# A change to a kernel

A Trainium2 kernel in raw Bass. Each change is traced through the code before it is run; then its result is given, and at the end why.

## The inputs

From the reference program:

~~~python
kernel_name = 'mk_gnn_preln_d4_gnn_r32_cd4fd2'
~~~

The reference program's inputs, by name, type and shape:

~~~text
x: float32 [3125, 64]
src: int32 [53125]
dst: int32 [53125]
edge_attr_64: float32 [53125, 64]
edge_weight: float32 [53125]
L1_gnn_W: float32 [64, 64]
L1_gnn_b: float32 [64]
L2_gnn_W_self: float32 [64, 64]
L2_gnn_W_neigh: float32 [64, 64]
L3_gnn_msg_W1: float32 [192, 128]
L3_gnn_msg_b1: float32 [128]
L3_gnn_msg_W2: float32 [128, 64]
L3_gnn_msg_b2: float32 [64]
L3_gnn_node_W1: float32 [128, 128]
L3_gnn_node_b1: float32 [128]
L3_gnn_node_W2: float32 [128, 64]
L3_gnn_node_b2: float32 [64]
L3_gnn_ln_scale: float32 [64]
L3_gnn_ln_offset: float32 [64]
~~~

## The kernel

This version passes the check below. Parts that the changes do not touch are left out, as marked.

~~~python
from contextlib import ExitStack
import concourse.bass as bass
from concourse import mybir
F32 = mybir.dt.float32
F16 = mybir.dt.float16
BF16 = mybir.dt.bfloat16
I32 = mybir.dt.int32
ALU = mybir.AluOpType
ACT = mybir.ActivationFunctionType
AX = mybir.AxisListType
N = 3125
E = 53125
D = 64
HID = 128
P = 128
NC = -(-N // P)
NPAD = NC * P
LASTN = N - (NC - 1) * P
T = -(-E // P)
FULL = E // P
TAIL = E - FULL * P
G = 4
Q = 4
IT = T // (G * Q)
ROUNDS = -(-NC // 4)
LAST_GROUP = T // G - 1
LAST_EDGES = E - LAST_GROUP * G * P
EPS = 1e-5
W = 128
assert T == G * Q * IT
B = 16
NB = -(-N // B)
WIDE = NB * B
KB = 4
BC = P // B
LASTB = NB - (NC - 1) * BC
KC, KG = 20, 5
THR = 208
def build(nc, x, src, dst, edge_attr, edge_weight, w1, b1, w2s, w2n, mw1, mb1, mw2, mb2,
          nw1, nb1, nw2, nb2, ln_scale, ln_offset, out):
    with ExitStack() as ctx:
        def sb(name, shape, dt=F32):
            return ctx.enter_context(nc.sbuf_tensor(name, shape, dt))
        def sem(name):
            return ctx.enter_context(nc.semaphore(name))
        table = nc.dram_tensor("table", [NPAD, D], F32, kind="Internal").ap()
        pr_table = nc.dram_tensor("pr_table", [NPAD + W, HID], F32, kind="Internal").ap()
        drel_flat = nc.dram_tensor("drel_flat", [T * P], F32, kind="Internal").ap()
        A = sb("A", [P, NC, WIDE], BF16)
        a_words = A[:, :, :].rearrange("p s d -> p (s d)").bitcast(F32)
        carved = {"prep": 0, "l3": 0}
        def carve(phase, n):
            at = carved[phase]
            carved[phase] = at + n
            assert at + n <= NC * WIDE // 2
            return a_words[:, at:at + n]
# ... lines 57 to 68 left out
        first_row = sb("first_row", [1, THR], I32)
        ident = sb("ident", [P, P])
        iota_row = sb("iota_row", [P, P])
        iota_p = sb("iota_p", [P, 1])
        iota_l = sb("iota_l", [P, P], F16)
        iota_r = sb("iota_r", [P, NC * B], F16)
        block_key = sb("block_key", [P, NC * BC])
        chunk_start = sb("chunk_start", [P, NC])
        ones = sb("ones", [P, 1])
        ones_row = sb("ones_row", [1, P])
        neg_half = sb("neg_half", [P, NC])
        w1_sb = sb("w1_sb", [D, D])
        w2_cat = sb("w2_cat", [D, 2 * D])
        w2_t = sb("w2_t", [2 * D, D])
        mw1_r = sb("mw1_r", [D, HID])
        b1_bc = sb("b1_bc", [P, D])
        xs = sb("xs", [P, NC, D])
        cur = sb("cur", [P, NC, D])
        pair = sb("pair", [P, NC * 2 * D])
        acc_mem = sb("acc_mem", [P, NPAD + W])
# ... lines 89 to 92 left out
        dinv0 = sb("dinv0", [P, NC])
        dinv0sq = sb("dinv0sq", [P, NC])
        dinv1 = sb("dinv1", [P, NC])
        rdeg = sb("rdeg", [P, NC])
        idx = sb("idx", [P, Q, G], I32)
        key_r, key_l, dst_c = (pair[:, k * 4 * P:(k + 1) * 4 * P] for k in range(3))
        total = pair[:, NC * D:2 * NC * D].rearrange("p (c d) -> p c d", d=D)
        hop = pair[:, 0:NC * D].rearrange("p (c d) -> p c d", d=D)
        rows1 = pair[:, 0:Q * G * D].rearrange("p (q j d) -> p q j d", q=Q, j=G)
        onehot1 = pair[:, Q * G * D:Q * G * (D + W)].rearrange("p (q j w) -> p q j w", q=Q, j=G)
        turn1 = pair[0:D, Q * G * (D + W):Q * G * (D + W) + P]
        h_nb = pair[:, :].rearrange("p (c d) -> p c d", d=2 * D)
        hs = h_nb[:, :, 0:D]
        nb = h_nb[:, :, D:2 * D]
        acc_h = acc_mem[:, :].bitcast(BF16)
        hot_r = acc_h[:, 0:2 * KB * NC * B].rearrange("p (b k v) -> p b k v", b=2, k=KB)
        hot_l = acc_h[:, 2 * KB * NC * B:2 * KB * (NC * B + P)].rearrange("p (b k v) -> p b k v", b=2, k=KB)
        w_parts = acc_h[:, 2 * KB * (NC * B + P):2 * KB * (NC * B + P) + 4 * P * 4].rearrange("p (t v) -> p t v", v=4)
        x_parts = acc_h[:, 0:NC * 3 * D].rearrange("p (s k d) -> p s k d", k=3, d=D)
        ln_tmp = acc_mem[:, 0:NC * D].rearrange("p (c d) -> p c d", d=D)
        acc_t = acc_mem[0:D, :]
        cur_h = cur[:, :, :].rearrange("p c d -> p (c d)").bitcast(BF16)
        hot_d = cur_h[:, 0:KG * 4 * P].rearrange("p (g k v) -> p g k v", g=KG, k=4)
        chunk_dst = cur[:, :, :].rearrange("p c d -> p (c d)")[:, KG * 2 * P:KG * 2 * P + KC]
        X = carve("l3", Q * G * 2 * D).rearrange("p (q j d) -> p q j d", q=Q, j=G)
        onehot3 = carve("l3", Q * G * W).rearrange("p (q j w) -> p q j w", q=Q, j=G)
        onehot_t = carve("l3", Q * G * P).rearrange("p (q e) -> p q e", q=Q)
        drel_bc = carve("l3", Q * G * P).rearrange("p (q e) -> p q e", q=Q)
        prw = carve("l3", Q * G * HID).rearrange("p (q j h) -> p q j h", q=Q, j=G)
        x_t = carve("l3", 2 * G * P).rearrange("p (r e) -> p r e", r=2)
# ... lines 123 to 140 left out
        big = ctx.enter_context(nc.psum_tensor("big", [P, 4, 512], F32))
        seg = ctx.enter_context(nc.psum_tensor("seg", [P, 4, 512], F32))
        big_nodes = big[:, :, :].rearrange("p a b -> p (a b)")[:, 0:NC * D].rearrange("p (c d) -> p c d", d=D)
        banks = [big[:, b, :] for b in range(4)] + [seg[:, b, :] for b in range(4)]
        ld_edges, ld_x, ld_w, ld_base, ld_l3 = sem("ld_edges"), sem("ld_x"), sem("ld_w"), sem("ld_base"), sem("ld_l3")
        fills = sem("fills")
        pads = sem("pads")
        drel_stored = sem("drel_stored")
        hots_ready = [sem(f"hots_ready{b}") for b in range(2)]
        block_built = [sem(f"block_built{b}") for b in range(2)]
        block_kept = [sem(f"block_kept{b}") for b in range(2)]
        hot_d_ready = [sem(f"hot_d_ready{g}") for g in range(KG)]
        hot_d_used = [sem(f"hot_d_used{g}") for g in range(KG)]
        chunk_dst_step = sem("chunk_dst_step")
        hop_done = [sem(f"hop_done{b}") for b in range(2)]
        hop_kept = [sem(f"hop_kept{b}") for b in range(2)]
        gathered = [sem(f"gathered{q}") for q in range(Q)]
        idx_ready = [sem(f"idx_ready{q}") for q in range(Q)]
        onehot_ready = [sem(f"onehot_ready{q}") for q in range(Q)]
        seg_done = [sem(f"seg_done{q}") for q in range(Q)]
        edges_loaded = [sem(f"edges_loaded{q}") for q in range(Q)]
        drel_loaded = [sem(f"drel_loaded{q}") for q in range(Q)]
# ... lines 163 to 172 left out
        pool_chain = sem("pool_chain")
        table_ready, table_stored = sem("table_ready"), sem("table_stored")
        rstd_in, rstd_out = sem("rstd_in"), sem("rstd_out")
        waits_carried = sem("waits_carried")
        tail_loaded = sem("tail_loaded")
        events = {}
        def ev(name):
            if name not in events:
                events[name] = sem(name)
            return events[name]
        def load_nodes(eng, row, at, n, top):
            _, v = nc.values_load_multi_w_load_instructions(
                row[0:1, bass.ds(at, n)], engines=[eng.engine], min_val=0, max_val=top,
                skip_runtime_bounds_check_because="node or tile numbers, bounded where they were made")
            return v
        block = ctx.enter_context(nc.Block())
        @block.sync
        def _(sp):
# ... lines 191 to 198 left out
            sp.dma_start(base_row[:, 0:FULL], dst[0:FULL * P].rearrange("(a t e) -> a t e", a=1, e=P)[:, :, 0],
                         allow_slow_non_contiguous=True).then_inc(ld_base, 16)
            sp.dma_start(base_row[:, FULL:T], dst[FULL * P:FULL * P + 1].rearrange("(a t) -> a t", a=1)).then_inc(ld_base, 16)
            for a, b in ((w1_sb[:, :], w1), (w2_cat[:, 0:D], w2s), (w2_cat[:, D:2 * D], w2n),
# ... lines 203 to 207 left out
            sp.dma_start(drel_flat[3 * P * P:T * P].rearrange("(p e) -> p e", e=P), flat_t[0:T - 3 * P, 3, :]).then_inc(drel_stored, 16)
            sp.wait_ge(fills, 9)
            sp.dma_start(pr_table[NPAD:NPAD + W, :], ident[:, :]).then_inc(ev("pr_stored"), 16)
            sp.wait_ge(table_ready, 1)
            sp.dma_start(table.rearrange("(c p) d -> p c d", p=P), cur[:, :, :]).then_inc(table_stored, 16)
# ... lines 213 to 229 left out
            def l3_loads(it, q, base, edges):
# ... lines 231 to 243 left out
                for j in range(G):
                    sp.dma_start(prw[:, q, j, :], pr_table[bass.ds(nodes[j], W), :]).then_inc(prw_loaded[q], 16)
            with sp.Fori(0, IT - 1) as it:
                for q in range(Q):
# ... lines 248 to 255 left out
        def _(pool):
            pool.memset(raw_dst[:, 3 * P:4 * P], 1000000).then_inc(pads, 1)
            pool.memset(raw_src[:, 3 * P:4 * P], 0).then_inc(pads, 1)
            pool.memset(raw_w[:, 3 * P:4 * P], 0.0).then_inc(pads, 1)
            pool.memset(xs[:, NC - 1, :], 0.0).then_inc(pads, 1)
            pool.memset(ident[:, :], 0.0).then_inc(pool_chain, 1)
            pool.wait_ge(pool_chain, 1)
            pool.affine_select(out=ident[:, :], in_=ident[:, :], compare_op=ALU.not_equal, fill=1.0,
                               base=0, pattern=[[-1, P]], channel_multiplier=1).then_inc(fills, 1)
            for tile, pattern, per_partition in (
                    (iota_row[:, :], [[1, P]], 0), (iota_p[:, :], [[1, 1]], 1), (iota_l[:, :], [[1, P]], 0),
                    (iota_r[:, :], [[1, NC * B]], 0), (block_key[:, :], [[P, NC * BC]], 0), (chunk_start[:, :], [[P, NC]], 0),
                    (starts, [[B, THR]], 0)):
                pool.iota(tile, pattern, base=0, channel_multiplier=per_partition,
                          allow_small_or_imprecise_dtypes=True).then_inc(fills, 1)
            pool.memset(ones[:, :], 1.0)
            pool.memset(neg_half[:, :], -0.5)
            pool.memset(ones_row[:, :], 1.0).then_inc(fills, 1)
            def powers(k):
                pool.wait_ge(rstd_in, k)
                pool.tensor_tensor(st_b[:, :], st_a[:, :], neg_half[:, :], ALU.pow).then_inc(rstd_out, 1)
            def gathers(g, rows):
                pool.wait_ge(table_stored, 16 * (g + 1))
                with pool.Fori(0, IT) as it:
                    for q in range(Q):
                        pool.wait_ge(idx_ready[q], g * IT + it + 1)
                        pool.wait_ge(seg_done[q], 1 + g * IT + it)
                        pool.sem_inc(waits_carried, 1)
                        for j in range(G):
                            pool.indirect_dma_start(
                                out=rows[:, q, j, 0:D], out_offset=None, in_=table,
                                in_offset=bass.IndirectOffsetOnAxis(ap=idx[:, q, j:j + 1], axis=0)).then_inc(gathered[q], 16)
            pool.wait_ge(fills, 9)
            powers(1)
            pool.wait_ge(ev("keys_ready"), 1)
            pool.wait_ge(ev("ranges_ready"), 1)
            def degree_hots(c):
                first = load_nodes(pool, first_row, c * BC, 1, T)[0]
                for g in range(KG):
                    pool.wait_ge(hot_d_used[g], 1 + c)
                pool.tensor_tensor(chunk_dst, dst_c[:, bass.ds(first, KC)], chunk_start[:, bass.ds(c, 1)].broadcast_to([P, KC]),
                                   ALU.subtract).then_inc(chunk_dst_step, 1)
                pool.wait_ge(chunk_dst_step, 1 + c)
                pool.sem_inc(waits_carried, 1)
                for g in range(KG):
                    for k in range(4):
                        op = pool.tensor_scalar(hot_d[:, g, k, :], iota_row[:, :], chunk_dst[:, 4 * g + k:4 * g + k + 1], None, ALU.is_equal)
                    op.then_inc(hot_d_ready[g], 1)
            with pool.Fori(0, NC) as c:
                degree_hots(c)
            powers(2)
            powers(3)
            powers(4)
            gathers(0, rows1)
            powers(5)
            powers(6)
            gathers(1, X)
            powers(7)
        def copy_idx(act, g, it, q):
            act.wait_ge(seg_done[q], 1 + g * IT + it)
            nc.scalar.copy(idx[:, q, :], src_i[:, bass.ds(it * (Q * G) + q * G, G)]).then_inc(idx_ready[q], 1)
        @block.scalar
        def _(act):
            for free in x_t_ready + hid_ready + msg_ready + block_kept:
                act.sem_inc(free, 1)
            act.wait_ge(ev("keys_ready"), 1)
            act.wait_ge(ev("ranges_ready"), 1)
            act.wait_ge(drel_stored, 32)
            def keep_blocks(c, blocks):
                for j in range(blocks):
                    b = j % 2
                    act.wait_ge(block_built[b], c * (BC // 2) + j // 2 + 2)
                    nc.scalar.copy(A[:, :, bass.ds(c * P + j * B, B)],
                                   big[:, b, 0:NC * B].rearrange("p (s d) -> p s d", d=B)).then_inc(block_kept[b], 1)
            with act.Fori(0, NC - 1) as c:
                keep_blocks(c, BC)
            keep_blocks(NC - 1, LASTB)
            for c in range(NC):
                act.wait_ge(ev("turn1_ps"), c + 1)
                nc.scalar.copy(turn1, seg[0:D, 0, 0:P]).then_inc(ev("turn1_ready"), 1)
            with act.Fori(0, IT) as it:
                for q in range(Q):
                    copy_idx(act, 0, it, q)
            for k in range(ROUNDS):
                n = min(4, NC - 4 * k) * P
                act.wait_ge(ev("turn2_ps"), k + 1)
                if k >= 2:
                    act.wait_ge(ev("turn2_used"), k - 1)
                nc.scalar.copy(turn2_ring[:, k % 2, 0:n], seg[:, k % 2, 0:n]).then_inc(ev("turn2_ready"), 1)
            for k in range(ROUNDS):
                n = min(4, NC - 4 * k) * P
                act.wait_ge(ev("h_ps"), k + 1)
                nc.scalar.copy(h_t[:, 4 * k * P:4 * k * P + n], seg[0:D, k % 4, 0:n]).then_inc(ev("h_t"), 1)
            for k in range(ROUNDS):
                chunks = min(4, NC - 4 * k)
                act.wait_ge(ev("pr_ps"), k + 1)
                nc.scalar.copy(pr_sb[:, 4 * k:4 * k + chunks, :],
                               big[:, k % 4, 0:chunks * HID].rearrange("p (c h) -> p c h", h=HID)).then_inc(ev("pr_copied"), 1)
            act.wait_ge(ev("pr_copied"), ROUNDS)
            act.sem_inc(ev("pr_ready"), 1)
            act.wait_ge(ld_l3, 15 * 16)
            with act.Fori(0, IT) as it:
                for q in range(Q):
                    copy_idx(act, 1, it, q)
                for s in range(Q + 2):
                    if s < Q:
                        r, k = s % 2, it * 2 + s // 2
                        act.wait_ge(transposed[r], k + 1)
                        act.wait_ge(hid_done[r], 1 + k)
                        nc.scalar.copy(x_t[:, r, :], big[:, r, :]).then_inc(x_t_ready[r], 1)
                    if 1 <= s <= Q:
                        r, k = (s - 1) % 2, it * 2 + (s - 1) // 2
# ... lines 368 to 387 left out
        def _(pe):
# ... lines 389 to 405 left out
            pe.wait_ge(ev("ranges_ready"), 1)
            def blocks_and_degrees(c, blocks):
                first = load_nodes(pe, first_row, c * BC, 1, T)[0]
                degree_groups = 0
                for j in range(blocks):
                    b = j % 2
                    use = c * (BC // 2) + j // 2
                    pe.wait_ge(hots_ready[b], use + 1)
                    pe.wait_ge(block_kept[b], use + 1)
                    for k in range(KB):
                        op = nc.tensor.matmul(big[:, b, 0:NC * B], hot_l[:, b, k, :], hot_r[:, b, k, :], start=(k == 0), stop=(k == KB - 1))
                    op.then_inc(block_built[b], 1)
                    while degree_groups < (j + 1) * KG // blocks:
                        g = degree_groups
                        pe.wait_ge(hot_d_ready[g], c + 1)
                        for k in range(4):
                            t = 4 * g + k
                            op = nc.tensor.matmul(seg[:, 0, bass.ds(c * 4, 4)], hot_d[:, g, k, :], w_parts[:, bass.ds(first + t, 1), :],
                                                  start=(t == 0), stop=(t == KC - 1))
                        op.then_inc(hot_d_used[g], 1)
                        degree_groups += 1
            with pe.Fori(0, NC - 1) as c:
                blocks_and_degrees(c, BC)
            blocks_and_degrees(NC - 1, LASTB)
            for b in range(2):
                pe.wait_ge(block_kept[b], 1 + NB // 2)
            pe.sem_inc(ev("degrees_ps"), 1)
            def dense_sums(n):
                pe.wait_ge(ev("parts_ready"), n + 1)
                def chunk(c, b, use, wide=P):
                    pe.wait_ge(hop_kept[b], use)
                    for s in range(NC):
                        at = c * P
                        op = nc.tensor.matmul(seg[0:wide, 2 + b, 0:3 * D], A[:, s, bass.ds(at, wide)], x_parts[:, s, :, :],
                                              start=(s == 0), stop=(s == NC - 1))
                    op.then_inc(hop_done[b], 1)
                with pe.Fori(0, NC // 2) as i:
                    for b in range(2):
                        chunk(2 * i + b, b, 1 + n * (NC // 2 + 1 - b) + i)
                chunk(NC - 1, 0, 1 + n * (NC // 2 + 1) + NC // 2, wide=LASTB * B)
            for n in range(3):
                dense_sums(n)
            pe.wait_ge(ev("conv1_in"), 1)
            for c in range(NC):
                nc.tensor.transpose(seg[0:D, 0, 0:P], cur[:, c, :], ident[:, :]).then_inc(ev("turn1_ps"), 1)
                pe.wait_ge(ev("turn1_ready"), c + 1)
                nc.tensor.matmul(big_nodes[:, c, :], turn1, w1_sb[:, :], start=(c % 8 == 0), stop=True,
                                 skip_group_check=True).then_inc(ev("turn1_used"), 1)
                pe.wait_ge(ev("turn1_used"), c + 1)
            with pe.Fori(0, IT) as it:
# ... lines 456 to 544 left out
            for k in range(ROUNDS + 1):
                if k < ROUNDS:
# ... lines 547 to 550 left out
                    nc.tensor.matmul(seg[:, k % 4, 0:n], nw1_h, h_t[:, cols], start=True, stop=False)
                    nc.tensor.matmul(seg[:, k % 4, 0:n], nw1_a, acc_t[:, cols], start=False, stop=True).then_inc(ev("y1_ps"), 1)
                if k >= 1:
                    pe.wait_ge(ev("y1_ready"), k)
                    for c in range(4 * k - 4, min(4 * k, NC)):
                        op = nc.tensor.matmul(big_nodes[:, c, :], y1_t[:, (k - 1) % 2, (c % 4) * P:(c % 4 + 1) * P], nw2_sb,
                                              start=True, stop=True)
                    op.then_inc(ev("y1_used"), 1)
        @block.vector
        def _(dve):
            dve.sem_inc(acc_step, Q * G)
            for free in hop_kept:
                dve.sem_inc(free, 1)
            links = [0]
            pows = [0]
            def link(op):
                links[0] += 1
                op.then_inc(dve_chain, 1)
                dve.wait_ge(dve_chain, links[0])
            def per_node(v):
                return v[:, :].rearrange("p (c a) -> p c a", a=1).broadcast_to([P, NC, D])
            def per_feature(v):
                return v.rearrange("p (a d) -> p a d", a=1).broadcast_to([P, NC, D])
            def invsqrt():
                pows[0] += 1
                dve.wait_ge(rstd_out, pows[0])
            def normalize(dst_, src_, tmp=ln_tmp):
                link(dve.tensor_reduce(st_a[:, :], src_, AX.X, ALU.add))
                link(dve.tensor_scalar(st_c[:, :], st_a[:, :], 1.0 / D, None, ALU.mult))
                link(dve.tensor_tensor(dst_, src_, per_node(st_c), ALU.subtract))
                link(dve.tensor_tensor(tmp, dst_, dst_, ALU.mult))
                link(dve.tensor_reduce(st_c[:, :], tmp, AX.X, ALU.add))
                dve.tensor_scalar(st_a[:, :], st_c[:, :], 1.0 / D, EPS, ALU.mult, ALU.add).then_inc(rstd_in, 1)
                invsqrt()
                link(dve.tensor_tensor(dst_, dst_, per_node(st_b), ALU.mult))
            def pre_ln(h):
                normalize(h, xs[:, :, :])
                link(dve.tensor_scalar(h, h, 0.0, None, ALU.max))
            def split(value, parts, rest):
                link(dve.tensor_copy(parts(0), value))
                link(dve.tensor_tensor(rest, value, parts(0), ALU.subtract))
                link(dve.tensor_copy(parts(1), rest))
                link(dve.tensor_tensor(rest, rest, parts(1), ALU.subtract))
                link(dve.tensor_copy(parts(2), rest))
            def edge_pass(n, onehot, weighted=False, l3=False):
                with dve.Fori(0, IT) as it:
                    for q in range(Q):
# ... lines 598 to 607 left out
                        if l3:
                            dve.wait_ge(drel_loaded[q], (it + 1) * 16)
                            dve.tensor_scalar(onehot_t[:, q, :], drel_bc[:, q, :], iota_p[:, 0:1], None, ALU.is_equal).then_inc(onehot_t_ready[q], 1)
                    for q in range(Q):
                        base = it * (Q * G) + q * G
                        bank = q % 2 if l3 else q
                        nodes = load_nodes(dve, base_row, base, G, N - 1)
                        dve.wait_ge(seg_done[q], 2 + n * IT + it)
                        for j in range(G):
                            dve.wait_ge(acc_step, Q * G + n * T + base + j)
                            window = acc_t[:, bass.ds(nodes[j], W)]
                            dve.tensor_tensor(window, window, seg[0:D, bank, j * W:(j + 1) * W], ALU.add).then_inc(acc_step, 1)
            def dense_sums(n, out_):
                def chunk(c, b, use, wide=P):
                    dve.wait_ge(hop_done[b], use)
                    dve.tensor_reduce(out_[0:wide, bass.ds(c, 1), :], seg[0:wide, 2 + b, 0:3 * D].rearrange("p (a k d) -> p a d k", a=1, k=3),
                                      AX.X, ALU.add).then_inc(hop_kept[b], 1)
                with dve.Fori(0, NC // 2) as i:
                    for b in range(2):
                        chunk(2 * i + b, b, 1 + n * (NC // 2 + 1 - b) + i)
                chunk(NC - 1, 0, 1 + n * (NC // 2 + 1) + NC // 2, wide=LASTB * B)
                dve.wait_ge(hop_kept[0], 1 + (n + 1) * (NC // 2 + 1))
                dve.wait_ge(hop_kept[1], 1 + (n + 1) * (NC // 2))
            dve.wait_ge(ld_edges, 9 * 16)
            dve.wait_ge(fills, 9)
            dve.tensor_scalar(dst_hi, raw_dst, 4, 7, ALU.logical_shift_right, ALU.logical_shift_left)
            dve.tensor_scalar(dst_lo, raw_dst, B - 1, None, ALU.bitwise_and)
            dve.tensor_scalar(src_hi, raw_src, 7, 4, ALU.logical_shift_right, ALU.logical_shift_left)
            link(dve.tensor_scalar(src_lo, raw_src, P - 1, None, ALU.bitwise_and))
            link(dve.tensor_copy(dst_t, raw_dst))
            dve.sem_inc(ev("dst_t_ready"), 1)
            dve.tensor_tensor(key_r_t, src_hi, dst_lo, ALU.add).then_inc(ev("key_r_t_ready"), 1)
            dve.tensor_tensor(key_l_t, src_lo, dst_hi, ALU.add).then_inc(ev("key_l_t_ready"), 1)
            dve.tensor_tensor(drel_t.rearrange("p (c e) -> p c e", e=P), raw_dst.rearrange("p (c e) -> p c e", e=P),
                              raw_dst.rearrange("p (c e) -> p c e", e=P)[:, :, 0:1].broadcast_to([P, 4, P]), ALU.subtract).then_inc(ev("drel_t_ready"), 1)
            dve.tensor_copy(src_t, raw_src).then_inc(ev("src_t_ready"), 1)
            for c in range(4):
# ... lines 645 to 647 left out
            for b, t in enumerate((dst_c, key_r, key_l, drel[:, :], src_i[:, :], wcol[:, :])):
                link(dve.tensor_copy(t, banks[b]))
            link(dve.memset(w_parts, 1.0))
            split(wcol[:, :], lambda k: w_parts[:, :, 1 + k], w_res)
            dve.wait_ge(ev("w2_ps"), 1)
            link(dve.tensor_copy(w2_t[:, :], banks[7][:, 0:D]))
            dve.sem_inc(ev("keys_ready"), 3)
            dve.wait_ge(ev("counts_ps"), 1)
            link(dve.tensor_scalar(first_row[:, :], banks[6][0:1, 0:THR], 1.0, 0.0, ALU.subtract, ALU.max))
            dve.sem_inc(ev("ranges_ready"), 3)
            dve.wait_ge(ld_x, 32)
            dve.wait_ge(ld_base, 32)
            normalize(total, xs[:, :, :], tmp=scratch)
            link(dve.tensor_scalar(total, total, 0.0, None, ALU.max))
            def block_hots(c, blocks):
                firsts = load_nodes(dve, first_row, c * BC, blocks, T)
                for j in range(blocks):
                    b = j % 2
                    dve.wait_ge(block_built[b], c * (BC // 2) + j // 2 + 1)
                    for k in range(KB):
                        t = firsts[j] + k
                        dve.tensor_scalar(hot_r[:, b, k, :], iota_r[:, :], key_r[:, bass.ds(t, 1)], None, ALU.is_equal)
                        op = dve.tensor_scalar(hot_l[:, b, k, :], iota_l[:, :], block_key[:, bass.ds(c * BC + j, 1)],
                                               key_l[:, bass.ds(t, 1)], ALU.add, ALU.is_equal)
                    op.then_inc(hots_ready[b], 1)
            with dve.Fori(0, NC - 1) as c:
                block_hots(c, BC)
            block_hots(NC - 1, LASTB)
            dve.wait_ge(ev("degrees_ps"), 1)
            for g in range(KG):
                dve.wait_ge(hot_d_used[g], 1 + NC)
            link(dve.tensor_copy(deg[:, :, :], seg[:, 0, 0:4 * NC].rearrange("p (c a) -> p c a", a=4)))
            link(dve.tensor_scalar(rdeg[:, :], deg[:, :, 0], 1.0, None, ALU.max))
            dve.tensor_copy(st_a[:, :], rdeg[:, :]).then_inc(rstd_in, 1)
            link(dve.tensor_scalar(st_c[:, :], deg[:, :, 0], 0.0, None, ALU.is_gt))
            invsqrt()
# ... lines 684 to 688 left out
            link(dve.tensor_scalar(dinv1[:, :], deg[:, :, 1], 0.0, None, ALU.is_gt))
            link(dve.tensor_tensor(st_c[:, :], deg[:, :, 1], dinv1[:, :], ALU.mult))
            link(dve.tensor_tensor(st_c[:, :], st_c[:, :], dinv1[:, :], ALU.subtract))
            dve.tensor_scalar(st_a[:, :], st_c[:, :], 1.0, None, ALU.add).then_inc(rstd_in, 1)
            invsqrt()
            link(dve.tensor_tensor(dinv1[:, :], dinv1[:, :], st_b[:, :], ALU.mult))
            def split_features(value, rest):
                split(value, lambda k: x_parts[:, :, k, :], rest)
                dve.sem_inc(ev("parts_ready"), 1)
            link(dve.memset(hop[:, NC - 1, :], 0.0))
            link(dve.tensor_tensor(cur[:, :, :], total, per_node(dinv0), ALU.mult))
            for n in range(3):
                split_features(cur[:, :, :], hop)
                dense_sums(n, hop)
                link(dve.tensor_tensor(cur[:, :, :], hop, per_node(dinv0), ALU.mult))
                link(dve.tensor_tensor(total, total, cur[:, :, :], ALU.add))
                if n < 2:
                    link(dve.tensor_tensor(cur[:, :, :], hop, per_node(dinv0sq), ALU.mult))
            link(dve.tensor_scalar(total, total, 0.25, None, ALU.mult))
            link(dve.tensor_tensor(xs[:, :, :], xs[:, :, :], total, ALU.add))
            pre_ln(cur[:, :, :])
            link(dve.tensor_tensor(cur[:, :, :], cur[:, :, :], per_node(dinv1), ALU.mult))
            link(dve.memset(acc_t, 0.0))
            dve.sem_inc(table_ready, 1)
            dve.sem_inc(ev("conv1_in"), 1)
            edge_pass(0, onehot1, weighted=True)
            dve.wait_ge(ev("conv1_out"), 1)
            link(dve.tensor_tensor(hop, big_nodes, per_node(dinv1), ALU.mult))
            link(dve.tensor_tensor(hop, hop, per_feature(b1_bc[:, :]), ALU.add))
            link(dve.scalar_tensor_tensor(xs[:, :, :], hop, 0.0, xs[:, :, :], ALU.max, ALU.add))
            pre_ln(hs)
            dve.wait_ge(table_stored, 16)
            split_features(hs, cur[:, :, :])
            link(dve.memset(cur[:, NC - 1, :], 0.0))
            dense_sums(3, cur)
            link(dve.tensor_tensor(nb, cur[:, :, :], per_node(rdeg), ALU.mult))
            dve.sem_inc(ev("nb_ready"), 1)
            dve.wait_ge(ev("turn2_used"), ROUNDS)
            link(dve.tensor_tensor(xs[:, :, :], xs[:, :, :], big_nodes, ALU.add))
            dve.sem_inc(ev("adjacency_over"), 1)
            pre_ln(hs)
            link(dve.memset(acc_t, 0.0))
# ... lines 731 to 733 left out
            edge_pass(1, onehot3, l3=True)
            dve.wait_ge(ev("y1_used"), ROUNDS)
            dve.wait_ge(ld_l3, 15 * 16)
            link(dve.tensor_tensor(nb, big_nodes, per_feature(nb2_bc), ALU.add))
# ... lines 738 to 740 left out
            link(dve.tensor_tensor(hs, hs, cur[:, :, :], ALU.add))
            dve.tensor_tensor(xs[:, :, :], xs[:, :, :], hs, ALU.add).then_inc(ev("out_ready"), 1)
_INS = ['x', 'src', 'dst', 'edge_attr_64', 'edge_weight', 'L1_gnn_W', 'L1_gnn_b', 'L2_gnn_W_self', 'L2_gnn_W_neigh',
        'L3_gnn_msg_W1', 'L3_gnn_msg_b1', 'L3_gnn_msg_W2', 'L3_gnn_msg_b2', 'L3_gnn_node_W1', 'L3_gnn_node_b1',
        'L3_gnn_node_W2', 'L3_gnn_node_b2', 'L3_gnn_ln_scale', 'L3_gnn_ln_offset']
_OUTS = [((N, D), 'float32')]
def kernel(**inputs):
# ... lines 748 to 753 left out
    for name in _INS:
        a = _np.ascontiguousarray(inputs[name])
        arrays[f"in_{name}_dram"] = a
        args.append(nc.dram_tensor(f"in_{name}_dram", a.shape, _mybir.dt.from_np(a.dtype), kind="ExternalInput").ap())
    for i, (shape, dtype) in enumerate(_OUTS):
        dt = _mybir.dt.from_np(_np.dtype(dtype))
        args.append(nc.dram_tensor(f"out_{i}_dram", shape, dt, kind="ExternalOutput").ap())
# ... lines 761 to 765 left out
~~~

## The check

Each version is built for the chip and then run in the instruction-level simulator with its race detector on. The run must end, and the outputs must be finite and agree with the reference within bounds. A version can fail by a data race, a semaphore race, a deadlock, NaN or inf, wrong values, a read of memory that it has not written, or a refusal by the build. The simulator fills memory that was never written with NaN and refuses most reads of bytes that still belong to an earlier tile. The race detector takes semaphore waits and drains, with what follows from them, as order. Queue order serves between TensorE's matmuls and transposes, except in the row-tile case below; on another engine it does not order a compute instruction's write after an earlier compute instruction's read, whatever the distance. It also counts as data races, when nothing orders them, two engines on one PSUM bank and 32-partition quadrant, reads included; two matmuls from different row tiles of one tiling mode into one bank and quadrant; and two Pool instructions in which different Q7 cores both read or both write the same 16 partitions, the cores being counted from each operand's start partition. A wait on an engine's compute instruction covers its earlier compute instructions. Most reads of SBUF or PSUM bytes last written under another tensor's name are refused, padding included.

## Change 1, to the kernel above

~~~diff
--- before.py
+++ after.py
@@ -35,6 +35,7 @@
 BC = P // B
 LASTB = NB - (NC - 1) * BC
 KC, KG = 20, 5
+LOW = 2048.0
 THR = 208
 def build(nc, x, src, dst, edge_attr, edge_weight, w1, b1, w2s, w2n, mw1, mb1, mw2, mb2,
           nw1, nb1, nw2, nb2, ln_scale, ln_offset, out):
@@ -46,7 +47,7 @@
         table = nc.dram_tensor("table", [NPAD, D], F32, kind="Internal").ap()
         pr_table = nc.dram_tensor("pr_table", [NPAD + W, HID], F32, kind="Internal").ap()
         drel_flat = nc.dram_tensor("drel_flat", [T * P], F32, kind="Internal").ap()
-        A = sb("A", [P, NC, WIDE], BF16)
+        A = sb("A", [P, NC, WIDE], F16)
         a_words = A[:, :, :].rearrange("p s d -> p (s d)").bitcast(F32)
         carved = {"prep": 0, "l3": 0}
         def carve(phase, n):
@@ -77,6 +78,7 @@
         ones = sb("ones", [P, 1])
         ones_row = sb("ones_row", [1, P])
         neg_half = sb("neg_half", [P, NC])
+        join = sb("join", [P, D])
         w1_sb = sb("w1_sb", [D, D])
         w2_cat = sb("w2_cat", [D, 2 * D])
         w2_t = sb("w2_t", [2 * D, D])
@@ -104,16 +106,17 @@
         h_nb = pair[:, :].rearrange("p (c d) -> p c d", d=2 * D)
         hs = h_nb[:, :, 0:D]
         nb = h_nb[:, :, D:2 * D]
-        acc_h = acc_mem[:, :].bitcast(BF16)
+        acc_h = acc_mem[:, :].bitcast(F16)
         hot_r = acc_h[:, 0:2 * KB * NC * B].rearrange("p (b k v) -> p b k v", b=2, k=KB)
         hot_l = acc_h[:, 2 * KB * NC * B:2 * KB * (NC * B + P)].rearrange("p (b k v) -> p b k v", b=2, k=KB)
-        w_parts = acc_h[:, 2 * KB * (NC * B + P):2 * KB * (NC * B + P) + 4 * P * 4].rearrange("p (t v) -> p t v", v=4)
-        x_parts = acc_h[:, 0:NC * 3 * D].rearrange("p (s k d) -> p s k d", k=3, d=D)
+        w_parts = acc_mem[:, :].bitcast(BF16)[:, 2 * KB * (NC * B + P):2 * KB * (NC * B + P) + 4 * P * 4].rearrange("p (t v) -> p t v", v=4)
+        half = NC * 2 * D
+        x_parts = [m.bitcast(F16)[:, 0:half].rearrange("p (s k d) -> p s k d", k=2, d=D)
+                   for m in (acc_mem[:, 0:half // 2], pair[:, 0:half // 2])]
+        sums_t = acc_mem[:, half // 2:half // 2 + 2 * 4 * P].rearrange("p (r e) -> p r e", r=2)
         ln_tmp = acc_mem[:, 0:NC * D].rearrange("p (c d) -> p c d", d=D)
         acc_t = acc_mem[0:D, :]
-        cur_h = cur[:, :, :].rearrange("p c d -> p (c d)").bitcast(BF16)
-        hot_d = cur_h[:, 0:KG * 4 * P].rearrange("p (g k v) -> p g k v", g=KG, k=4)
-        chunk_dst = cur[:, :, :].rearrange("p c d -> p (c d)")[:, KG * 2 * P:KG * 2 * P + KC]
+        hot_d = cur[:, :, :].rearrange("p c d -> p (c d)").bitcast(F16)[:, 0:KG * 4 * P].rearrange("p (g k v) -> p g k v", g=KG, k=4)
         X = carve("l3", Q * G * 2 * D).rearrange("p (q j d) -> p q j d", q=Q, j=G)
         onehot3 = carve("l3", Q * G * W).rearrange("p (q j w) -> p q j w", q=Q, j=G)
         onehot_t = carve("l3", Q * G * P).rearrange("p (q e) -> p q e", q=Q)
@@ -151,9 +154,6 @@
         block_kept = [sem(f"block_kept{b}") for b in range(2)]
         hot_d_ready = [sem(f"hot_d_ready{g}") for g in range(KG)]
         hot_d_used = [sem(f"hot_d_used{g}") for g in range(KG)]
-        chunk_dst_step = sem("chunk_dst_step")
-        hop_done = [sem(f"hop_done{b}") for b in range(2)]
-        hop_kept = [sem(f"hop_kept{b}") for b in range(2)]
         gathered = [sem(f"gathered{q}") for q in range(Q)]
         idx_ready = [sem(f"idx_ready{q}") for q in range(Q)]
         onehot_ready = [sem(f"onehot_ready{q}") for q in range(Q)]
@@ -270,7 +270,15 @@
                           allow_small_or_imprecise_dtypes=True).then_inc(fills, 1)
             pool.memset(ones[:, :], 1.0)
             pool.memset(neg_half[:, :], -0.5)
-            pool.memset(ones_row[:, :], 1.0).then_inc(fills, 1)
+            pool.memset(ones_row[:, :], 1.0)
+            pool.memset(join[0:D, :], 0.0).then_inc(pool_chain, 1)
+            pool.memset(join[D:2 * D, :], 0.0).then_inc(pool_chain, 1)
+            pool.wait_ge(pool_chain, 3)
+            pool.affine_select(out=join[0:D, :], in_=join[0:D, :], compare_op=ALU.not_equal, fill=1.0,
+                               base=0, pattern=[[-1, D]], channel_multiplier=1).then_inc(pool_chain, 1)
+            pool.affine_select(out=join[D:2 * D, :], in_=join[D:2 * D, :], compare_op=ALU.not_equal, fill=1.0 / LOW,
+                               base=0, pattern=[[-1, D]], channel_multiplier=1).then_inc(fills, 1)
+            pool.wait_ge(pool_chain, 4)
             def powers(k):
                 pool.wait_ge(rstd_in, k)
                 pool.tensor_tensor(st_b[:, :], st_a[:, :], neg_half[:, :], ALU.pow).then_inc(rstd_out, 1)
@@ -287,22 +295,6 @@
                                 in_offset=bass.IndirectOffsetOnAxis(ap=idx[:, q, j:j + 1], axis=0)).then_inc(gathered[q], 16)
             pool.wait_ge(fills, 9)
             powers(1)
-            pool.wait_ge(ev("keys_ready"), 1)
-            pool.wait_ge(ev("ranges_ready"), 1)
-            def degree_hots(c):
-                first = load_nodes(pool, first_row, c * BC, 1, T)[0]
-                for g in range(KG):
-                    pool.wait_ge(hot_d_used[g], 1 + c)
-                pool.tensor_tensor(chunk_dst, dst_c[:, bass.ds(first, KC)], chunk_start[:, bass.ds(c, 1)].broadcast_to([P, KC]),
-                                   ALU.subtract).then_inc(chunk_dst_step, 1)
-                pool.wait_ge(chunk_dst_step, 1 + c)
-                pool.sem_inc(waits_carried, 1)
-                for g in range(KG):
-                    for k in range(4):
-                        op = pool.tensor_scalar(hot_d[:, g, k, :], iota_row[:, :], chunk_dst[:, 4 * g + k:4 * g + k + 1], None, ALU.is_equal)
-                    op.then_inc(hot_d_ready[g], 1)
-            with pool.Fori(0, NC) as c:
-                degree_hots(c)
             powers(2)
             powers(3)
             powers(4)
@@ -330,12 +322,22 @@
             with act.Fori(0, NC - 1) as c:
                 keep_blocks(c, BC)
             keep_blocks(NC - 1, LASTB)
+            def copy_sums(n):
+                for k in range(ROUNDS):
+                    cols = min(4 * P, WIDE - 4 * k * P)
+                    act.wait_ge(ev("sums_ps"), n * ROUNDS + k + 1)
+                    if n * ROUNDS + k >= 2:
+                        act.wait_ge(ev("sums_nodes"), n * ROUNDS + k - 1)
+                    nc.scalar.copy(sums_t[:, k % 2, 0:cols], seg[:, 2 + k % 2, 0:cols]).then_inc(ev("sums_t"), 1)
+            for n in range(3):
+                copy_sums(n)
             for c in range(NC):
                 act.wait_ge(ev("turn1_ps"), c + 1)
                 nc.scalar.copy(turn1, seg[0:D, 0, 0:P]).then_inc(ev("turn1_ready"), 1)
             with act.Fori(0, IT) as it:
                 for q in range(Q):
                     copy_idx(act, 0, it, q)
+            copy_sums(3)
             for k in range(ROUNDS):
                 n = min(4, NC - 4 * k) * P
                 act.wait_ge(ev("turn2_ps"), k + 1)
@@ -431,18 +433,26 @@
                 pe.wait_ge(block_kept[b], 1 + NB // 2)
             pe.sem_inc(ev("degrees_ps"), 1)
             def dense_sums(n):
-                pe.wait_ge(ev("parts_ready"), n + 1)
-                def chunk(c, b, use, wide=P):
-                    pe.wait_ge(hop_kept[b], use)
+                parts = x_parts[n % 2 if n < 3 else 0]
+                pe.wait_ge(ev("parts_ready"), [1, 1 + ROUNDS, 1 + 2 * ROUNDS, 2 + 2 * ROUNDS][n])
+                def turn_round(k):
+                    pe.wait_ge(ev("sums_t"), n * ROUNDS + k + 1)
+                    for c in range(4 * k, min(4 * k + 4, NC)):
+                        wide = min(P, WIDE - c * P)
+                        op = nc.tensor.matmul(big_nodes[0:wide, c, :], sums_t[:, k % 2, (c % 4) * P:(c % 4) * P + wide], join[:, :],
+                                              start=True, stop=True)
+                    op.then_inc(ev("sums_nodes"), 1)
+                for k in range(ROUNDS):
+                    cols = min(4 * P, WIDE - 4 * k * P)
+                    if n * ROUNDS + k >= 2:
+                        pe.wait_ge(ev("sums_t"), n * ROUNDS + k - 1)
                     for s in range(NC):
-                        at = c * P
-                        op = nc.tensor.matmul(seg[0:wide, 2 + b, 0:3 * D], A[:, s, bass.ds(at, wide)], x_parts[:, s, :, :],
+                        op = nc.tensor.matmul(seg[:, 2 + k % 2, 0:cols], parts[:, s, :, :], A[:, s, 4 * k * P:4 * k * P + cols],
                                               start=(s == 0), stop=(s == NC - 1))
-                    op.then_inc(hop_done[b], 1)
-                with pe.Fori(0, NC // 2) as i:
-                    for b in range(2):
-                        chunk(2 * i + b, b, 1 + n * (NC // 2 + 1 - b) + i)
-                chunk(NC - 1, 0, 1 + n * (NC // 2 + 1) + NC // 2, wide=LASTB * B)
+                    op.then_inc(ev("sums_ps"), 1)
+                    if k:
+                        turn_round(k - 1)
+                turn_round(ROUNDS - 1)
             for n in range(3):
                 dense_sums(n)
             pe.wait_ge(ev("conv1_in"), 1)
@@ -559,8 +569,6 @@
         @block.vector
         def _(dve):
             dve.sem_inc(acc_step, Q * G)
-            for free in hop_kept:
-                dve.sem_inc(free, 1)
             links = [0]
             pows = [0]
             def link(op):
@@ -617,17 +625,6 @@
                             dve.wait_ge(acc_step, Q * G + n * T + base + j)
                             window = acc_t[:, bass.ds(nodes[j], W)]
                             dve.tensor_tensor(window, window, seg[0:D, bank, j * W:(j + 1) * W], ALU.add).then_inc(acc_step, 1)
-            def dense_sums(n, out_):
-                def chunk(c, b, use, wide=P):
-                    dve.wait_ge(hop_done[b], use)
-                    dve.tensor_reduce(out_[0:wide, bass.ds(c, 1), :], seg[0:wide, 2 + b, 0:3 * D].rearrange("p (a k d) -> p a d k", a=1, k=3),
-                                      AX.X, ALU.add).then_inc(hop_kept[b], 1)
-                with dve.Fori(0, NC // 2) as i:
-                    for b in range(2):
-                        chunk(2 * i + b, b, 1 + n * (NC // 2 + 1 - b) + i)
-                chunk(NC - 1, 0, 1 + n * (NC // 2 + 1) + NC // 2, wide=LASTB * B)
-                dve.wait_ge(hop_kept[0], 1 + (n + 1) * (NC // 2 + 1))
-                dve.wait_ge(hop_kept[1], 1 + (n + 1) * (NC // 2))
             dve.wait_ge(ld_edges, 9 * 16)
             dve.wait_ge(fills, 9)
             dve.tensor_scalar(dst_hi, raw_dst, 4, 7, ALU.logical_shift_right, ALU.logical_shift_left)
@@ -651,16 +648,17 @@
             split(wcol[:, :], lambda k: w_parts[:, :, 1 + k], w_res)
             dve.wait_ge(ev("w2_ps"), 1)
             link(dve.tensor_copy(w2_t[:, :], banks[7][:, 0:D]))
-            dve.sem_inc(ev("keys_ready"), 3)
+            dve.sem_inc(ev("keys_ready"), 1)
             dve.wait_ge(ev("counts_ps"), 1)
             link(dve.tensor_scalar(first_row[:, :], banks[6][0:1, 0:THR], 1.0, 0.0, ALU.subtract, ALU.max))
-            dve.sem_inc(ev("ranges_ready"), 3)
+            dve.sem_inc(ev("ranges_ready"), 1)
             dve.wait_ge(ld_x, 32)
             dve.wait_ge(ld_base, 32)
             normalize(total, xs[:, :, :], tmp=scratch)
             link(dve.tensor_scalar(total, total, 0.0, None, ALU.max))
             def block_hots(c, blocks):
                 firsts = load_nodes(dve, first_row, c * BC, blocks, T)
+                groups = 0
                 for j in range(blocks):
                     b = j % 2
                     dve.wait_ge(block_built[b], c * (BC // 2) + j // 2 + 1)
@@ -670,6 +668,14 @@
                         op = dve.tensor_scalar(hot_l[:, b, k, :], iota_l[:, :], block_key[:, bass.ds(c * BC + j, 1)],
                                                key_l[:, bass.ds(t, 1)], ALU.add, ALU.is_equal)
                     op.then_inc(hots_ready[b], 1)
+                    while groups < (j + 1) * KG // blocks:
+                        dve.wait_ge(hot_d_used[groups], 1 + c)
+                        for k in range(4):
+                            t = firsts[0] + 4 * groups + k
+                            op = dve.tensor_scalar(hot_d[:, groups, k, :], iota_l[:, :], chunk_start[:, bass.ds(c, 1)],
+                                                   dst_c[:, bass.ds(t, 1)], ALU.add, ALU.is_equal)
+                        op.then_inc(hot_d_ready[groups], 1)
+                        groups += 1
             with dve.Fori(0, NC - 1) as c:
                 block_hots(c, BC)
             block_hots(NC - 1, LASTB)
@@ -692,18 +698,30 @@
             dve.tensor_scalar(st_a[:, :], st_c[:, :], 1.0, None, ALU.add).then_inc(rstd_in, 1)
             invsqrt()
             link(dve.tensor_tensor(dinv1[:, :], dinv1[:, :], st_b[:, :], ALU.mult))
-            def split_features(value, rest):
-                split(value, lambda k: x_parts[:, :, k, :], rest)
-                dve.sem_inc(ev("parts_ready"), 1)
-            link(dve.memset(hop[:, NC - 1, :], 0.0))
+            def split_features(buf, value, rest, cols=slice(0, NC)):
+                parts = x_parts[buf]
+                link(dve.tensor_copy(parts[:, cols, 0, :], value))
+                link(dve.tensor_tensor(rest, value, parts[:, cols, 0, :], ALU.subtract))
+                link(dve.tensor_scalar(parts[:, cols, 1, :], rest, LOW, None, ALU.mult))
             link(dve.tensor_tensor(cur[:, :, :], total, per_node(dinv0), ALU.mult))
+            split_features(0, cur[:, :, :], hop)
+            dve.sem_inc(ev("parts_ready"), 1)
             for n in range(3):
-                split_features(cur[:, :, :], hop)
-                dense_sums(n, hop)
-                link(dve.tensor_tensor(cur[:, :, :], hop, per_node(dinv0), ALU.mult))
-                link(dve.tensor_tensor(total, total, cur[:, :, :], ALU.add))
-                if n < 2:
-                    link(dve.tensor_tensor(cur[:, :, :], hop, per_node(dinv0sq), ALU.mult))
+                for k in range(ROUNDS):
+                    cols = slice(4 * k, min(4 * k + 4, NC))
+                    rows = slice(0, LASTB * B if k == ROUNDS - 1 else P)
+                    wide = cols.stop - cols.start
+                    sums = big_nodes[rows, cols, :]
+                    dve.wait_ge(ev("sums_nodes"), n * ROUNDS + k + 1)
+                    link(dve.tensor_tensor(cur[rows, cols, :], sums, per_node(dinv0)[rows, cols, :], ALU.mult))
+                    link(dve.tensor_tensor(total[rows, cols, :], total[rows, cols, :], cur[rows, cols, :], ALU.add))
+                    if n < 2:
+                        parts = x_parts[(n + 1) % 2]
+                        link(dve.tensor_tensor(cur[rows, cols, :], sums, per_node(dinv0sq)[rows, cols, :], ALU.mult))
+                        link(dve.tensor_copy(parts[rows, cols, 0, :], cur[rows, cols, :]))
+                        link(dve.tensor_tensor(cur[rows, cols, :], cur[rows, cols, :], parts[rows, cols, 0, :], ALU.subtract))
+                        link(dve.tensor_scalar(parts[rows, cols, 1, :], cur[rows, cols, :], LOW, None, ALU.mult))
+                        dve.sem_inc(ev("parts_ready"), 1)
             link(dve.tensor_scalar(total, total, 0.25, None, ALU.mult))
             link(dve.tensor_tensor(xs[:, :, :], xs[:, :, :], total, ALU.add))
             pre_ln(cur[:, :, :])
@@ -718,10 +736,14 @@
             link(dve.scalar_tensor_tensor(xs[:, :, :], hop, 0.0, xs[:, :, :], ALU.max, ALU.add))
             pre_ln(hs)
             dve.wait_ge(table_stored, 16)
-            split_features(hs, cur[:, :, :])
-            link(dve.memset(cur[:, NC - 1, :], 0.0))
-            dense_sums(3, cur)
-            link(dve.tensor_tensor(nb, cur[:, :, :], per_node(rdeg), ALU.mult))
+            split_features(0, hs, cur[:, :, :])
+            dve.sem_inc(ev("parts_ready"), 1)
+            link(dve.memset(nb[:, NC - 1, :], 0.0))
+            for k in range(ROUNDS):
+                cols = slice(4 * k, min(4 * k + 4, NC))
+                rows = slice(0, LASTB * B if k == ROUNDS - 1 else P)
+                dve.wait_ge(ev("sums_nodes"), 3 * ROUNDS + k + 1)
+                link(dve.tensor_tensor(nb[rows, cols, :], big_nodes[rows, cols, :], per_node(rdeg)[rows, cols, :], ALU.mult))
             dve.sem_inc(ev("nb_ready"), 1)
             dve.wait_ge(ev("turn2_used"), ROUNDS)
             link(dve.tensor_tensor(xs[:, :, :], xs[:, :, :], big_nodes, ALU.add))
~~~

### Trace

1. Hunks in order.
- `LOW = 2048.0`; `A` BF16 to F16; new tile `join` [128,64] fp32.
- `acc_h` F16; `w_parts` stays BF16; `x_parts` two F16 buffers (`acc_mem` words 0:1600, `pair` words 0:1600); `sums_t` is `acc_mem` words 1600:2624; `hot_d` F16; `chunk_dst` gone.
- Semaphores `chunk_dst_step`, `hop_done`, `hop_kept` removed.
- Pool: builds `join` (`pool_chain`, `fills`); `degree_hots` removed.
- ACT: `copy_sums`, `seg` banks 2/3 to `sums_t`; events `sums_ps`, `sums_t`, `sums_nodes`.
- PE: new `dense_sums`, with `turn_round` writing `big_nodes`.
- DVE: old `dense_sums` removed; `keys_ready`, `ranges_ready` increment 1; `hot_d` built in `block_hots`; per-round hop loop; per-round `nb`.

2. Constants. NC=25, ROUNDS=7, NB=196, WIDE=3136, BC=8, LASTB=196-192=4, so the last chunk has 64 rows. `big_nodes` chunk c is 64 fp32 columns, so it lies in `big` bank c//8. Round k covers chunks 4k..4k+3: rounds 0,1 use bank 0, rounds 2,3 bank 1, rounds 4,5 bank 2, round 6 bank 3.

3. Pool `join`. `pool_chain` reaches 1 from `ident`, 3 after both memsets; the wait for 3 precedes both selects. `fills` still totals 1+7+1=9, the ninth on the last select, which covers earlier Pool instructions. Do cores clash? The check counts cores from each operand's start partition. `memset(join[0:D])` and `memset(join[D:2*D])` write disjoint partitions 0:64 and 64:128, so no 16 partitions are shared by different cores. The selects follow the wait and are likewise disjoint. Whether the index in the second select counts from partition 64 or from 0, the Trainium skill does not say; it would affect values only.

4. Removed Pool block. Its waits were `keys_ready`, `ranges_ready`, `hot_d_used`, `chunk_dst_step`. The remaining printed waiters on the first two ask for 1, which the new increments give. `powers(2)` still waits on `rstd_in`, so Pool's order is held.

5. `hot_d` on DVE. For blocks=8, (j+1)*5//8 is 0,1,1,2,3,3,4,5, the same schedule as PE's loop. DVE waits `hot_d_used[g] >= 1+c`. PE increments once per chunk and the later wait is `1 + NC`, so one priming increment exists; it lies in left-out lines. At c=1, g=0 DVE needs PE's chunk-0 group 0, which needs only chunk-0 DVE work: no cycle. Both pointer scalars, `chunk_start` and `dst_c`, are fp32, so they share a dtype, as "DVE: scalar operands, raw-bit mode, write accounting and state across instructions" in the Trainium skill requires of two pointer scalars. iota+128c == dst matches the old dst-128c == iota. The degree matmul now pairs F16 `hot_d` with BF16 `w_parts`; whether mixed 16-bit operands build, the Trainium skill does not say. This stays an open risk of refusal.

6. Shapes. Sum matmul: lhsT `parts[:, s, :, :]` is 128x128 F16, rhs up to 512 columns of `A`, output `seg[:, 2 + k % 2, 0:cols]` within one bank; last round cols=3136-3072=64. `turn_round`: lhsT fp32 `sums_t` slice, rhs `join` 128x64, output 64 columns. `sums_t` ends at word 2624 of 3328. All fit.

7. `seg` banks 2/3 and `sums_t`. At global round r=7n+k PE waits `sums_t >= r-1`, meaning copy r-2 is done. With 7 rounds the parity breaks at hop boundaries: r=6 (k=6) and r=7 (k=0) both use bank 2. Is that exposed? PE runs `turn_round(6)`, waiting `sums_t >= 7`, before r=7, so bank 2 is free. ACT's copy r=7 into `sums_t[:, 0]` waits `sums_nodes >= 6` only, while `turn_round(6)` reads slot 0; but it also waits `sums_ps >= 8`, a later PE instruction, which covers `turn_round(6)`. Closed by that wait.

8. Who writes `x_parts[1]` rows 64:128 of chunk 24? At n=0, k=6 `rows = slice(0, 64)`, so only 64 rows are written. `pair` words 1536:1600 on rows 64:128 then hold either `dst_c`-region neighbours or `rest=hop` from the first `split_features`, which wrote `pair[0:1600]` on all rows as fp32. Read as F16 these may be arbitrary patterns, multiplied by zero rows of `A`; a NaN pattern would spread. The padded `xs` rows are zero, so `total`, `cur` and the rest are zero there provided `dinv0` is finite, which gives zero bits. This is met in hop 1 at the earliest.

9. `big_nodes` in hop 0, by hand. PE order:
- k=0: 25 sum matmuls, `sums_ps`=1.
- k=1: 25 matmuls, `sums_ps`=2; `turn_round(0)` waits `sums_t >= 1`, writes chunks 0..3 (bank 0, columns 0:256), `sums_nodes`=1.
- k=2: waits `sums_t >= 1`; 25 matmuls; `turn_round(1)` waits `sums_t >= 2`, writes chunks 4..7 (bank 0, columns 256:512).

DVE at k=0: `dve.wait_ge(ev("sums_nodes"), 1)`, then reads `big_nodes[rows, 0:4, :]`, bank 0 on all 128 partitions, twice (`dinv0`, then `dinv0sq`).

10. Does anything order those reads against `turn_round(1)`? PE's waits between are on `sums_t` alone. `sums_t` is raised by ACT, whose copy r=1 waits `sums_ps >= 2` only (the `sums_nodes` wait starts at r=2 and is a PE event anyway). PE's one wait on DVE is `parts_ready` at the top of `dense_sums(0)`, value 1, raised before these reads. In the other direction DVE waits only `sums_nodes >= 1`, not 2. So the DVE read of bank 0 and the PE write of bank 0 are unordered both ways. "PSUM — Partial Sum Buffer" in the Trainium skill states that two engines on one bank and quadrant collide even at disjoint columns, and the check counts this as a data race. The detector works from semaphore order, so the 25 matmuls between do not count. The same pairing recurs at rounds 2/3 and 4/5 in every hop and in the `nb` loop. The old code avoided it by alternating banks under `hop_kept`.

11. Remaining waits. `parts_ready` values 1, 8, 15, 16 match DVE's increments: 1, plus 7, plus 7, plus 1. Hop n+1's writes to `big_nodes` follow all DVE reads of hop n through that wait. `conv1_in` orders hop 2's reads before the `turn1` matmuls. For n=3, `conv1_out` reads of `big_nodes` precede `parts_ready` 16. ACT's `copy_sums(3)` sits before `turn2_ps`, matching DVE's `nb_ready` order; PE's call for n=3 is in left-out lines. No deadlock appears.

12. Weighing. A build refusal over the F16/BF16 matmul in step 5 would come earlier but rests on no stated rule. The F16 stale-row and precision concerns come later or appear closed. The bank-0 conflict of step 10 follows from printed lines on every schedule and is met in hop 0, round 0 against round 1. The forecast is a data race on `big` bank 0 between DVE and PE.

Verdict before the run: it fails with a data race (chance of passing: 6 in 100).

### Result

The version failed with a data race.

~~~text
RaceCondition: Serialization hazard (Pool instruction with Q7 core 4 writing SBUF partitions 64-79 then Pool instruction with Q7 core 0 writing SBUF partitions 64-79): the earlier instruction is Pool instruction #20 and engine Pool is only synchronized with Pool instructions through #9 when the current instruction issues; two Q7 cores both reading, or both writing, the same 16 SBUF partitions at the same time can corrupt data and hang the Pool engine (seen on trn2 hardware). Make the Pool engine wait for the earlier instruction's completion before it issues the current one.
Earlier instruction:
I-447 :  PL Memset out=[dt.float32@neg_half_set:[[25, 128], [1, 25]]] mode=Const constant=3204448256 
Current instruction:
I-450 :  PL Memset out=[dt.float32@join_set+4096:[[64, 64], [1, 64]]] mode=Const constant=0  update:S[pool_chain]++1
~~~

## Trying a fix

Message: `neg_half` covers 128 partitions, so core 4 writes 64-79. `memset(join[D:2 * D, :], 0.0)` starts at 64, so core 0 writes 64-79. Before I-450 nothing awaits #20, I-447; Pool is synchronized only through #9, and the wait for 3 comes afterwards. The added half-tile memset sets this off; step 3 compared only the halves. A wait, an explicit drain or matching cores would repair it. Building all of `join` from partition 0 supplies matching cores, also for the second select, whose diagonal becomes base `-D`. Separately, step 10's fault stands: DVE reads round 0 in `big` bank 0 while `turn_round(1)` may write it. DVE must await both rounds of a bank, in the hop and `nb` loops; that needs no new semaphore.

~~~diff
--- before.py
+++ after.py
@@ -272,12 +272,11 @@
             pool.memset(neg_half[:, :], -0.5)
             pool.memset(ones_row[:, :], 1.0)
-            pool.memset(join[0:D, :], 0.0).then_inc(pool_chain, 1)
-            pool.memset(join[D:2 * D, :], 0.0).then_inc(pool_chain, 1)
+            pool.memset(join[:, :], 0.0).then_inc(pool_chain, 1)
+            pool.wait_ge(pool_chain, 2)
+            pool.affine_select(out=join[:, :], in_=join[:, :], compare_op=ALU.not_equal, fill=1.0,
+                               base=0, pattern=[[-1, D]], channel_multiplier=1).then_inc(pool_chain, 1)
             pool.wait_ge(pool_chain, 3)
-            pool.affine_select(out=join[0:D, :], in_=join[0:D, :], compare_op=ALU.not_equal, fill=1.0,
-                               base=0, pattern=[[-1, D]], channel_multiplier=1).then_inc(pool_chain, 1)
-            pool.affine_select(out=join[D:2 * D, :], in_=join[D:2 * D, :], compare_op=ALU.not_equal, fill=1.0 / LOW,
-                               base=0, pattern=[[-1, D]], channel_multiplier=1).then_inc(fills, 1)
-            pool.wait_ge(pool_chain, 4)
+            pool.affine_select(out=join[:, :], in_=join[:, :], compare_op=ALU.not_equal, fill=1.0 / LOW,
+                               base=-D, pattern=[[-1, D]], channel_multiplier=1).then_inc(fills, 1)
             def powers(k):
                 pool.wait_ge(rstd_in, k)
@@ -713,5 +712,5 @@
                     wide = cols.stop - cols.start
                     sums = big_nodes[rows, cols, :]
-                    dve.wait_ge(ev("sums_nodes"), n * ROUNDS + k + 1)
+                    dve.wait_ge(ev("sums_nodes"), n * ROUNDS + min(k | 1, ROUNDS - 1) + 1)
                     link(dve.tensor_tensor(cur[rows, cols, :], sums, per_node(dinv0)[rows, cols, :], ALU.mult))
                     link(dve.tensor_tensor(total[rows, cols, :], total[rows, cols, :], cur[rows, cols, :], ALU.add))
@@ -743,5 +742,5 @@
                 cols = slice(4 * k, min(4 * k + 4, NC))
                 rows = slice(0, LASTB * B if k == ROUNDS - 1 else P)
-                dve.wait_ge(ev("sums_nodes"), 3 * ROUNDS + k + 1)
+                dve.wait_ge(ev("sums_nodes"), 3 * ROUNDS + min(k | 1, ROUNDS - 1) + 1)
                 link(dve.tensor_tensor(nb[rows, cols, :], big_nodes[rows, cols, :], per_node(rdeg)[rows, cols, :], ALU.mult))
             dve.sem_inc(ev("nb_ready"), 1)
~~~

Every write to `join` now gives core 4 partitions 64-79, as `neg_half` does. `pool_chain` runs 1, 2, 3 and `fills` still ends at 9. DVE waits for 2, 4, 6 and 7 rounds per hop; within a hop PE waits only on ACT, so no cycle forms, and `parts_ready` guards the next hop. The risks left are the F16 with BF16 degree matmul, F16 precision and the lines left out. A pass is likelier than not. Chance of passing: 76 in 100.

The patched version passed the check.

The run confirms that the patched version builds and passes; it was not run on a chip. The patch cures the Pool fault and keeps the change. The two VectorE waits also order each shared-bank pair that step 10 named, but no run reported that conflict or tested those hunks alone. They give up overlap: VectorE no longer reads round 0 before `turn_round(1)` ends. A wait for `pool_chain` to reach 2 between the two old memsets would also have ordered the reported Pool pair, but it was not run.

## Why change 1 failed

The rule comes from the check and the message: Q7 cores are counted from each operand's start partition, and two different cores may not both read, or both write, the same 16 partitions unordered, even in different tensors. The `neg_half` line also stands in the passing kernel, where the Pool operands whose definitions are printed start at partition 0, so among them each group of 16 partitions keeps one core.

The message says that such a pair can corrupt data and hang the Pool engine, as seen on trn2.

The trace in hindsight. The outcome was reached by a wrong cause. Step 10 decided it, with a `big` bank conflict that lies later and that no run reported. The patched version lacks that conflict: VectorE waits for both rounds of a bank before it reads either.

Step 3 is false at "no 16 partitions are shared by different cores". It left the earlier Pool writes out of the comparison, and step 12 inherited the miss.

The F16/BF16 matmul builds, and step 8's stale rows pass in the simulator. The index of a select that starts at partition 64 stays open, since the patched version has no such operand.

Steps 5 and 11 rested in part on left-out lines, and step 8 assumed a finite `dinv0`.

To carry over. When a change adds or moves a Pool compute instruction, count the cores of each operand from that operand's start partition. Compare them, reads with reads and writes with writes, with every other Pool compute instruction that no wait orders against it, whatever tensor it touches.
